# A change to a kernel

A Trainium2 kernel in raw Bass. Each change is traced through the code before it is run; then its result is given, and at the end why.

## The inputs

From the reference program:

~~~python
kernel_name = 'mk_prb_d2_jaxref_r8_631ba5'
~~~

The reference program's inputs, by name, type and shape:

~~~text
L0_attn_x: float32 [2, 1024, 128]
L0_attn_Wq: float32 [128, 128]
L0_attn_bq: float32 [128]
L0_attn_Wk: float32 [128, 128]
L0_attn_bk: float32 [128]
L0_attn_Wv: float32 [128, 128]
L0_attn_bv: float32 [128]
L0_attn_Wo: float32 [128, 128]
L0_attn_bo: float32 [128]
L0_ffn_Wr: float32 [8, 128]
L0_ffn_W1: float32 [8, 128, 512]
L0_ffn_b1: float32 [8, 512]
L0_ffn_W2: float32 [8, 512, 128]
L0_ffn_b2: float32 [8, 128]
L1_attn_Wq: float32 [1024, 128]
L1_attn_Wk: float32 [256, 128]
L1_attn_Wv: float32 [256, 128]
L1_attn_Wo: float32 [128, 1024]
L1_ffn_W_in: float32 [2040, 128]
L1_ffn_b_in: float32 [2040]
L1_ffn_W_out: float32 [128, 2040]
~~~

## The kernel

This version passes the check below. Parts that the changes do not touch are left out, as marked.

~~~python
import math
from contextlib import ExitStack
import numpy as np
import concourse.bass as bass
from concourse import mybir
ALU = mybir.AluOpType
ACT = mybir.ActivationFunctionType
AX = mybir.AxisListType
F32 = mybir.dt.float32
BF16 = mybir.dt.bfloat16
P = 128
B, S, D = 2, 1024, 128
NT = B * S // P
TB = S // P
# ... lines 15 to 35 left out
    def __init__(self, eng, sem, start=0):
        self.eng, self.sem, self.start, self.n = eng, sem, start, 0
# ... lines 38 to 43 left out
def wait(eng, sem, value):
    if not (isinstance(value, int) and value <= 0):
        eng.wait_ge(sem, value)
class Room:
    def __init__(self, nc, ctx, stage):
        self.nc, self.ctx, self.stage = nc, ctx, stage
    def sb(self, name, shape, dt=F32):
        return self.ctx.enter_context(self.nc.sbuf_tensor(f"{self.stage}_{name}", shape, dt))
    def ps(self, name, shape, dt=F32):
        return self.ctx.enter_context(self.nc.psum_tensor(f"{self.stage}_{name}", shape, dt))
    def sem(self, name):
        return self.ctx.enter_context(self.nc.semaphore(f"{self.stage}_{name}"))
# ... lines 56 to 73 left out
def project_layer0(nc, g):
    with ExitStack() as ctx:
# ... lines 76 to 105 left out
        with nc.Block() as block:
            @block.sync
            def _(sp):
                sp.dma_start(g.x[:, :, :], g.d_x.rearrange("b (j p) d -> p (b j) d", p=P)).then_inc(x_in, 16)
                for dst, src in ((g.ident, g.d_ident), (g.identb, g.d_identb), (wq, g.d_wq0), (wk, g.d_wk0),
                                 (wv, g.d_wv0), (wr, g.d_wr), (bq, g.d_bq0), (bk, g.d_bk0), (bv, g.d_bv0),
                                 (g.maskq, g.d_maskq), (g.maskk, g.d_maskk), (g.desc, g.d_desc)):
                    sp.dma_start(dst[:, :], src).then_inc(w_in, 16)
                sp.dma_start(g.w1[:, :, :], g.d_w1.rearrange("e d h -> d e h")).then_inc(g.experts_in, 16)
                sp.dma_start(g.w2[:, :, :, :], g.d_w2.rearrange("e (c p) d -> p e c d", p=P)).then_inc(g.experts_in, 16)
                sp.dma_start(g.b1[:, :, :], g.d_b1.rearrange("e (c p) -> p e c", p=P),
                             allow_slow_non_contiguous=True).then_inc(g.experts_in, 16)
                sp.wait_ge(low_ready, 2 * NCQ)
                sp.wait_ge(mid_ready, 2 * NCQ)
                for w, order in enumerate(((0, 1, 0, 1, 2, 0), (0, 0, 1, 1, 0, 2))):
                    for b in range(B):
                        for s, part in enumerate(order):
                            sp.dma_start(g.d_stack0[w, b, :, s * DH0:(s + 1) * DH0, :],
                                         parts[:, w, part, b * S:(b + 1) * S]).then_inc(saved, 16)
                sp.wait_ge(saved, 16 * 2 * B * 6)
            @block.vector
            def _(dve):
                dve.memset(g.ones[:, :], 1.0).then_inc(ones_ready, 1)
                dve.memset(g.onesb[:, :], 1.0).then_inc(ones_ready, 1)
                dve.memset(g.v0[:, :, :, :], 1.0).then_inc(ones_ready, 1)
                chain = Chain(dve, step)
                dve.wait_ge(x_in, 16)
                norm_rows(dve, chain, g.x, xn, stats, mv, rs, t1, var_ready, root_ready)
                dve.wait_ge(ones_ready, 3)
                for u in range(2 * NCQ):
                    w, c = u // NCQ, u % NCQ
                    cols = slice(c * CH, (c + 1) * CH)
                    dve.wait_ge(high_ready, 2 * (u + 1))
                    if u >= 2:
                        dve.wait_ge(low_ready, u - 1)
                    dve.tensor_tensor(rest[:, u % 2, :], full[:, u % 2, :], parts[:, w, 0, cols],
                                      ALU.subtract).then_inc(rest_ready, 1)
                    dve.wait_ge(mid_ready, u + 1)
                    dve.tensor_tensor(parts[:, w, 2, cols], rest[:, u % 2, :], parts[:, w, 1, cols],
                                      ALU.subtract).then_inc(low_ready, 1)
                for t in range(NT):
                    dve.wait_ge(v_ready, t + 1)
                    dst = g.v0[:, (t // TB) * H0:(t // TB + 1) * H0, t % TB, 0:DH0]
                    dve.tensor_copy(dst, ps_v[:, t % 2, 0:P].rearrange("p (h d) -> p h d", d=DH0)).then_inc(v_kept, 1)
                dve.wait_ge(r_ready, 1)
                dve.tensor_copy(g.logits[:, :, :], ps_r[:, :, :]).then_inc(v_kept, 1)
            @block.scalar
            def _(act):
                act.wait_ge(var_ready, 1)
                act.activation(rs[:, 1, :], rs[:, 0, :], ACT.Sqrt).then_inc(root_ready, 1)
                for c in range(NCQ):
                    act.wait_ge(turned, c + 1)
                    act.activation(g.xnT[:, c * CH:(c + 1) * CH], ps_t[:, c % 2, :], ACT.Copy).then_inc(xnT_ready, 1)
                act.wait_ge(w_in, 16 * 12)
                for u in range(2 * NCQ):
                    w, c = u // NCQ, u % NCQ
                    cols = slice(c * CH, (c + 1) * CH)
                    bias = (bq, bk)[w]
                    act.wait_ge(prod_ready, u + 1)
                    if u >= 2:
                        act.wait_ge(rest_ready, u - 1)
                    act.activation(full[:, u % 2, :], ps_p[:, u % 2, :], ACT.Identity,
                                   bias=bias[:, 0:1]).then_inc(high_ready, 1)
                    act.activation(parts[:, w, 0, cols], ps_p[:, u % 2, :], ACT.Identity,
                                   bias=bias[:, 0:1]).then_inc(high_ready, 1)
                    act.wait_ge(rest_ready, u + 1)
                    act.activation(parts[:, w, 1, cols], rest[:, u % 2, :], ACT.Copy).then_inc(mid_ready, 1)
            @block.tensor
            def _(pe):
# ... lines 175 to 199 left out
def attend_layer0(nc, g):
    with ExitStack() as ctx:
# ... lines 202 to 232 left out
        NU = len(UNITS)
# ... lines 234 to 242 left out
        def heads(eng, section):
            for n in range(NQ):
                section(n, 0, n)
            with eng.Fori(1, NH // NQ - 1) as i:
                for h in range(NQ):
                    section(i * NQ + h, i, h)
            for n in range(NH - NQ, NH + 1):
                section(n, n // NQ, n % NQ)
        with nc.Block() as block:
            @block.sync
            def _(sp):
                def load(n, h):
                    stacks = g.d_stack0.rearrange("w b h r n -> w (b h) r n")
                    sp.dma_start(q[0:ROWS0, h, :], stacks[0, bass.ds(n, 1)]).then_inc(qk_in[h], 16)
                    sp.dma_start(k[0:ROWS0, h, :], stacks[1, bass.ds(n, 1)]).then_inc(qk_in[h], 16)
                sp.wait_ge(blank, 2)
                for h in range(NQ):
                    load(h, h)
                with sp.Fori(1, NH // NQ) as i:
                    for h in range(NQ):
                        sp.wait_ge(col_ready, i * (NQ * CU) + (h - NQ + 1) * CU)
                        load(i * NQ + h, h)
            @block.gpsimd
            def _(pool):
                def values(n, p, first=False):
                    if not first:
                        pool.wait_ge(pv_done, n - 1)
                    src = g.v0.rearrange("p n j w -> p n (j w)")[:, bass.ds(n, 1), :]
                    pool.tensor_copy(v[:, p, :, 0:VW0], src.rearrange("p o (j w) -> p (o j) w", w=VW0)).then_inc(v_ready, 1)
                pool.wait_ge(blank, 3)
                values(0, 0, True)
                values(1, 1, True)
                with pool.Fori(1, NH // 2) as i:
                    values(i * 2, 0)
                    values(i * 2 + 1, 1)
            @block.tensor
            def _(pe):
                def row_unit(n, i4, h, unit, u):
# ... lines 281 to 283 left out
                    if u == 0:
                        pe.wait_ge(qk_in[h], i4 * 32 + 32)
                    wait(pe, row_read, unit - 1)
# ... lines 287 to 292 left out
                def pv(n, p, x):
                    bank = 0 if x == 1 else 1
                    if x == 0:
                        pe.wait_ge(v_ready, n + 1)
                        wait(pe, out_read, n)
# ... lines 298 to 312 left out
                def section(n, i4, h):
                    p = h % 2
                    rows = not (is_at(n, NH - 1) or is_at(n, NH))
                    ahead = iter(range(NU if rows else 0))
                    def rows_ahead(count):
                        for u in [u for _, u in zip(range(count), ahead)]:
                            nh = (h + 1) % NQ
                            row_unit(n + 1, i4 + (h + 1) // NQ, nh, row_base(n) + u, u)
                    if not is_at(n, NH):
                        wait(pe, col_read, n * CU - 1)
# ... lines 323 to 328 left out
                    for j in range(TB):
                        if not is_at(n, NH):
                            wait(pe, col_read, n * CU + j)
# ... lines 332 to 359 left out
                heads(pe, section)
            @block.scalar
            def _(act):
                def section(n, i4, h):
                    p = h % 2
                    if not is_at(n, NH):
                        act.wait_ge(col_ready, n * CU + 1)
                        act.activation(q[SHIFT0:SHIFT0 + NSH, h, :], ps_col[0:NSH, p, :], ACT.Copy).then_inc(col_read, 1)
                    for j in range(TB):
                        if not is_at(n, NH):
                            act.wait_ge(col_ready, n * CU + (j + 2))
                            if j == 0:
                                wait(act, pv_done, n - 1)
                            act.activation(prob[:, p, PO[j]:PO[j] + S - j * P], ps_col[:, (p + j + 1) % 2, 0:S - j * P],
                                           ACT.Exp, scale=SCALE).then_inc(col_read, 1)
                        if j == 5 and not is_at(n, 0):
                            act.wait_ge(pv_done, n)
                            if not is_at(n, 1):
                                act.wait_ge(row_ready, row_base(n - 1) + (2 if is_at(n, NH) else NU + 2))
                            act.activation(oT[:, :], ps_out[:, :], ACT.Copy).then_inc(out_read, 1)
                heads(act, section)
            @block.vector
            def _(dve):
                def peaks(n, p, base):
# ... lines 384 to 391 left out
                    wait(dve, col_ready, n * CU - (2 * CU - 1))
# ... lines 393 to 398 left out
                def keep(n, base):
                    wait(dve, kept, n)
# ... lines 401 to 408 left out
                    o = g.o0[:, bass.ds(b, 1), :, bass.ds((n % H0) * DH0, DH0)]
# ... lines 410 to 412 left out
                def section(n, i4, h):
                    rows = not (is_at(n, NH - 1) or is_at(n, NH))
                    if rows:
                        peaks(n + 1, 1 - h % 2, row_base(n))
                    if not is_at(n, 0):
                        keep(n - 1, row_base(n) + (NU if rows else 0))
# ... lines 419 to 426 left out
                heads(dve, section)
def run_experts(nc, g):
    with ExitStack() as ctx:
# ... lines 430 to 444 left out
        with nc.Block() as block:
            @block.sync
            def _(sp):
                sp.dma_start(g.win[:, :], g.d_win).then_inc(g.trees_in, 16)
                sp.dma_start(g.bin32[:, :], g.d_bin).then_inc(g.trees_in, 16)
                sp.dma_start(g.wout[:, 0:NCH - 1, :], g.d_wout[0:(NCH - 1) * P, :].rearrange(
                    "(c p) d -> p c d", p=P)).then_inc(g.trees_in, 16)
                sp.dma_start(g.wout[0:LASTW, NCH - 1, :], g.d_wout[(NCH - 1) * P:WIDTH, :]).then_inc(g.trees_in, 16)
            @block.tensor
            def _(pe):
                pe.wait_ge(w_in, 48)
                def second(c, e, first):
                    s = c * NE + e
                    pe.wait_ge(h_read, s * HC + HC)
                    if not (first and e < 2):
                        pe.wait_ge(y_read, (s - 1) * TC)
                    for t in range(TC):
                        for hc in range(HC):
                            m = pe.matmul(ps_y[:, e % 2, t, :], hid[:, e % 2, hc, t * P:(t + 1) * P],
                                          w2[:, e, hc, :], start=(hc == 0), stop=(hc == HC - 1))
                    m.then_inc(y_ready, 1)
                def chunk(c, first):
                    for e in range(NE):
                        for hc in range(HC):
                            if not (first and e == 0):
                                pe.wait_ge(h_read, (c * NE + e) * HC + (hc - 3))
                            pe.matmul(ps_h[:, hc, :], w1[:, e, hc * P:(hc + 1) * P],
                                      g.xnT[:, bass.ds(c * CH, CH)], start=True, stop=True).then_inc(h_ready, 1)
                        if e >= 1:
                            second(c, e - 1, first)
                    second(c, NE - 1, first)
                chunk(0, True)
                with pe.Fori(1, NCK) as c:
                    chunk(c, False)
            @block.scalar
            def _(act):
                act.wait_ge(exp_in, 1)
                act.activation(pr[:, :, :], ta[:, :, :], ACT.Exp).then_inc(exp_out, 1)
                act.wait_ge(w_in, 48)
                def chunk(c, first):
                    for e in range(NE):
                        for hc in range(HC):
                            s = (c * NE + e) * HC + hc
                            act.wait_ge(h_ready, s + 1)
                            if hc == 0 and not (first and e < 2):
                                act.wait_ge(y_ready, c * NE + (e - 1))
                            act.activation(hid[:, e % 2, hc, :], ps_h[:, hc, :], ACT.Gelu,
                                           bias=b1[:, e, hc:hc + 1]).then_inc(h_read, 1)
                chunk(0, True)
                with act.Fori(1, NCK) as c:
                    chunk(c, False)
            @block.vector
            def _(dve):
# ... lines 498 to 520 left out
                def chunk(c):
                    for e in range(NE):
                        for t in range(TC):
# ... lines 524 to 526 left out
                            a = acc[:, bass.ds(c * CH + t * P, P)]
                            w = comb[:, bass.ds(c * (TC * NE) + (t * NE + e), 1)]
# ... lines 529 to 535 left out
def project_layer1(nc, g):
    with ExitStack() as ctx:
        r = Room(nc, ctx, "p1")
# ... lines 539 to 598 left out
        NU = len(UNITS)
# ... lines 600 to 602 left out
        with nc.Block() as block:
            @block.sync
            def _(sp):
                for dst, src in ((wo[:, :], g.d_wo0), (bo[:, :], g.d_bo0), (b2[:, :], g.d_b2),
                                 (wv[:, :], g.d_wv1), (cos[:, :], g.d_cos), (sin[:, :], g.d_sin),
                                 (wqk[:, :, :], g.d_wqk1.rearrange("i (m o) -> i m o", o=P)),
                                 (wqk_rot[:, :, :], g.d_wqk1r.rearrange("i (m o) -> i m o", o=P)),
                                 (own[:, :, :], g.d_own.rearrange("p (m h) -> p m h", h=H1)),
                                 (quantile[:, :, :], g.d_quantile.rearrange("p (k i) -> p k i", i=TB))):
                    sp.dma_start(dst, src).then_inc(w_in, 16)
                sp.wait_ge(w_in, 16 * 10)
                for v, (b, m, half) in enumerate(UNITS):
                    sp.wait_ge(full_ready, v + 1)
                    cols = slice(half * CH, (half + 1) * CH)
                    if m < MQ:
                        dst = g.d_q1[b, m * P:(m + 1) * P, cols]
                    else:
                        dst = g.d_k1[b, (m - MQ) * P:(m - MQ + 1) * P, cols]
                    sp.dma_start(dst, full[:, v % NBUF, :]).then_inc(saved[v % NBUF], 16)
                for p in range(NBUF):
                    sp.wait_ge(saved[p], 16 * NU // NBUF)
            @block.tensor
            def _(pe):
# ... lines 626 to 734 left out
            @block.vector
            def _(dve):
# ... lines 737 to 785 left out
                spread, base, trial, floor = (g.search[:, :, kind, :] for kind in range(4))
# ... lines 787 to 793 left out
            @block.gpsimd
            def _(pool):
# ... lines 796 to 822 left out
            @block.scalar
            def _(act):
# ... lines 825 to 863 left out
                act.wait_ge(blank, 1)
                for s in range(NG):
                    keep_gram(s)
                    if s % 2 and s >= 3:
                        shorten(s // 2 - 1)
                for u in range(AHEAD - 1, NQU):
                    shorten(u)
                    if u >= 2 * MQ and u % MQ == 0:
                        keep_rows(u // MQ - 2)
                for group in range(2 * B - 2, 2 * B):
                    keep_rows(group)
                act.wait_ge(stat_ready, 1)
                act.activation(mu[:, :], ps_q[:, 0, NM:2 * NM], ACT.Copy).then_inc(mu_ready, 1)
                act.wait_ge(spot_ready, 1)
                act.activation(sd[:, :], var[:, :], ACT.Sqrt).then_inc(sd_ready, 1)
def attend_layer1(nc, g):
    with ExitStack() as ctx:
        r = Room(nc, ctx, "a1")
        NH = B * H1
        GRP = H1 // KV1
        ROUNDS = TOPK // 8
        COUNTS = 3
        NB = 16
        NSC = 4
        AIM = AIM1
        STEADY = 16.0
# ... lines 890 to 896 stand in the diff
        HALF = TB // 2
        CHUNKS = [(c, max(c, lo), lo + HALF) for lo in (HALF, 0) for c in range(lo + HALF)]
        TU = len(CHUNKS)
        EARLY_CHUNKS = 2 * HALF
        NTAL = COUNTS * TB
        PROJ = [(t // 3, t % 3) for t in range(6)] + [(0, 0), (0, 1)]
        assert TU % 2 == 0
        q = r.sb("q", [P, 2, S])
        k = r.sb("k", [P, 2, S])
        sc = r.sb("sc", [P, NSC, PW])
        below = r.sb("below", [P, PW])
        spare = r.sb("spare", [P, S])
        trash = r.sb("trash", [P, 2, S], BF16)
        kT = r.sb("kT", [P, 2, CH])
        v = r.sb("v", [P, 2, TB, VW1])
        oT = r.sb("oT", [P, S])
        wo = r.sb("wo", [VW1, H1, P + 1])
        short = r.sb("short", [P, PW], BF16)
        maskq = r.sb("maskq", [P, P], BF16)
        minus = r.sb("minus", [P, P], BF16)
        iota = r.sb("iota", [P, TB, NB])
        wide = r.sb("wide", [P, TB])
        wide_aim = r.sb("wide_aim", [P, TB])
        ceiling = r.sb("ceiling", [P, TB])
        limit = r.sb("limit", [P, TB])
        peak = r.sb("peak", [P, NSC, TB])
        search = r.sb("search", [P, 2, 2 + COUNTS, TB])
        gap = r.sb("gap", [P, TB])
        balance = r.sb("balance", [P, 2, COUNTS, TB])
        above2 = r.sb("above2", [P, COUNTS, TB])
# ... lines 927 to 929 left out
        square = r.sb("square", [P, TB])
        num = r.sb("num", [P, TB])
        den = r.sb("den", [P, TB])
        fac = r.sb("fac", [P, TB])
        low2 = r.sb("low2", [P, COUNTS, TB])
        far = r.sb("far", [P, COUNTS, TB])
        found2 = r.sb("found2", [P, TB])
        found = r.sb("found", [P, TB])
        sorted_ = r.sb("sorted", [P, TB, NB])
        hit = r.sb("hit", [P, TB, NB])
        picked = r.sb("picked", [P, TB, NB])
        hits = r.sb("hits", [P, TB])
        bad = r.sb("bad", [P, 4, TB])
        verdict = r.sb("verdict", [P, TB + 1])
        flag = r.sb("flag", [1, TB + 1], mybir.dt.int32)
        again = r.sb("again", [P, ROUNDS, 8])
        thr = r.sb("thr", [P, TB])
        cutoff = r.sb("cutoff", [P, 2, TB])
        rec = r.sb("rec", [P, TB])
        ps_s = r.ps("ps_s", [P, 2, S])
        ps_t = r.ps("ps_t", [P, 2, CH])
        ps_o = r.ps("ps_o", [P, 2, CH])
        ps_flag = ps_t[0:1, 0, 0:TB + 1]
        projected = [ps_o[:, x, 0:3 * (P + 1)].rearrange("p (t w) -> p t w", w=P + 1) for x in range(2)]
        qk_in = [r.sem(f"qk_in{i}") for i in range(2)]
        v_in = [r.sem(f"v_in{i}") for i in range(2)]
# ... lines 956 to 967 stand in the diff
            return n + 1 < NH, 0 <= n < NH, 1 <= n <= NH, 2 <= n <= NH + 1, 3 <= n <= NH + 2
        def sections(eng, section):
            for n in range(-1, NSC):
                section(n, n // NSC, n % NSC)
            with eng.Fori(1, NH // NSC - 1) as i:
                for h in range(NSC):
                    section(i * NSC + h, i, h)
            for n in range(NH - NSC, NH + 3):
                section(n, n // NSC, n % NSC)
        def columns(h, i):
            return sc[:, h % NSC, OFF[i]:OFF[i] + (i + 1) * P]
        def lows(i):
            return below[:, OFF[i]:OFF[i] + (i + 1) * P]
        spread, base, trials = search[:, :, 0, :], search[:, :, 1, :], search[:, :, 2:2 + COUNTS, :]
        with nc.Block() as block:
            @block.sync
            def _(sp):
                def load(n, p):
                    qs = g.d_q1.rearrange("b (h r) n -> (b h) r n", r=DH1)[bass.ds(n, 1)]
                    ks = g.d_k1.rearrange("b (h r) n -> (b h) r n", r=DH1)[bass.ds(n // GRP, 1)]
                    sp.dma_start(q[0:DH1, p, :], qs).then_inc(qk_in[p], 16)
                    sp.dma_start(k[0:DH1, p, :], ks).then_inc(qk_in[p], 16)
                def load_v(n, p):
                    vs = g.v1.rearrange("p n j w -> p n (j w)")[:, bass.ds(n // GRP, 1), :]
                    sp.dma_start(v[:, p, :, :].rearrange("p j w -> p (j w)"),
                                 vs.rearrange("p n w -> p (n w)")).then_inc(v_in[p], 16)
# ... lines 994 to 1018 left out
            @block.tensor
            def _(pe):
                def scores(n, i2, p, j):
                    i = TILE[j]
                    if j == 0:
                        pe.wait_ge(qk_in[p], i2 * 32 + 32)
                    wait(pe, s_kept, n * TB + (j - 1))
# ... lines 1026 to 1033 left out
                def turn(n, h, x):
# ... lines 1035 to 1039 left out
                    wait(pe, t_read, n * TU + (x - 1))
                    for a in range(hi - lo):
                        i, out = lo + a, ps_t[:, x % 2, a * P:(a + 1) * P]
                        pe.matmul(out, columns(h, i)[:, c * P:(c + 1) * P], g.ident[:, :], is_transpose=True,
# ... lines 1044 to 1047 left out
                def weigh(n, n2, p, x):
                    c, lo, hi = CHUNKS[x]
                    if x == 0:
                        wait(pe, x_kept, n * TB)
# ... lines 1052 to 1056 left out
                def project(n, t):
# ... lines 1058 to 1062 left out
                    weights = wo.rearrange("p h w -> p (h w)")[:, bass.ds((n % H1) * (P + 1), P + 1)]
                    m = pe.matmul(projected[x][:, a, :], oT[0:VW1, t * P:(t + 1) * P], weights, start=True, stop=True)
                    m.then_inc(proj_ready, 1)
                def section(n, i4, h):
                    ahead, _, _, gating, leaving = parts_of(n)
                    late = not isinstance(n, int) or n + 2 < NH
                    p1 = (h + 1) % 2
                    i2 = i4 * 2 + (h + 1) // 2
                    if gating:
                        pe.wait_ge(verdict_ready, n - 1)
                        wait(pe, t_read, (n - 2) * TU)
                        pe.matmul(ps_flag, g.ones[:, 0:1], verdict[:, :], start=True, stop=True).then_inc(flag_back, 1)
                    if is_at(n, -1):
                        scores(0, 0, 0, 0)
                        scores(0, 0, 0, 1)
                    if ahead:
                        scores(n + 1, i2, p1, 2)
                    if leaving:
                        for t in range(6):
                            project(n - 3, t)
                    if ahead:
                        scores(n + 1, i2, p1, 3)
                    if leaving:
                        project(n - 3, 6)
                        project(n - 3, 7)
                    if gating:
                        turn(n - 2, h + 2, 0)
                        turn(n - 2, h + 2, 1)
                    for x in range(TU):
                        if gating:
                            weigh(n - 2, i4 * 2 + h // 2 - 1, h % 2, x)
                            if x + 2 < TU:
                                turn(n - 2, h + 2, x + 2)
                        if ahead and x < HALF:
                            scores(n + 1, i2, p1, HALF + x)
                        if late and x in (9, 11):
                            scores(n + 2, i4 * 2 + (h + 2) // 2, 1 - p1, x // 2 - 4)
# ... lines 1100 to 1129 stand in the diff
                    i = TILE[s]
                    p = h % 2
                    if c == 0:
                        act.wait_ge(s_kept, n * TB + (s + 1))
                        if s == 0:
                            act.wait_ge(seeded, n + 1)
                    elif s == 0:
                        act.wait_ge(moved, n * (COUNTS - 1) + c)
                    u = c * TB + s
                    wait(act, tallied, n * NTAL + (u - 1))
                    act.activation(trash[:, u % 2, 0:(i + 1) * P], columns(h, i), ACT.Sign,
                                   scale=-1.0, bias=trials[:, p, c, i:i + 1],
                                   accum_out=balance[:, p, c, i:i + 1]).then_inc(tallied, 1)
                def gate(n, h, j):
                    i = TILE[j]
                    if j == 0:
                        act.wait_ge(cutoff_ready, n + 1)
                        wait(act, t_ready, n * TU)
                    act.activation(short[:, OFF[i]:OFF[i] + (i + 1) * P], columns(h, i), ACT.Relu, scale=-STEEP,
                                   bias=cutoff[:, h % 2, i:i + 1]).then_inc(gated, 1)
                def weights(n, x):
                    _, lo, hi = CHUNKS[x]
                    act.wait_ge(t_ready, n * TU + (x + 1))
                    wait(act, pv_done, n * TU + (x - 1))
                    w = (hi - lo) * P
                    act.activation(kT[:, x % 2, 0:w], ps_t[:, x % 2, 0:w], ACT.Exp).then_inc(t_read, 1)
                def copy_out(n):
                    act.wait_ge(pv_done, n * TU + TU)
                    wait(act, proj_ready, n * TB)
                    for x in range(2):
                        act.activation(oT[0:VW1, x * CH:(x + 1) * CH], ps_o[0:VW1, x, :], ACT.Copy).then_inc(oT_ready, 1)
                def section(n, i4, h):
                    _, counting, _, gating, leaving = parts_of(n)
                    for s in range(TB):
                        if counting:
                            count(n, h, 0, s)
                        if leaving and s == 1:
                            copy_out(n - 3)
                    if gating:
                        for j in range(HALF):
                            gate(n - 2, h + 2, j)
                    for s in range(TB):
                        if counting:
                            count(n, h, 1, s)
                        if gating and s % 2:
                            weights(n - 2, s // 2)
                    if gating:
                        for j in range(HALF, TB):
                            gate(n - 2, h + 2, j)
                        weights(n - 2, HALF)
                    for s in range(TB):
                        if counting:
                            count(n, h, 2, s)
                        if gating and s % 2:
                            weights(n - 2, HALF + 1 + s // 2)
                    if gating:
                        for x in range(2 * HALF + 1, TU):
                            weights(n - 2, x)
                act.wait_ge(blank, 3)
                sections(act, section)
            @block.vector
            def _(dve):
                def section(n, i4, h):
                    ahead, counting, sorting, gating, leaving = parts_of(n)
                    p, p1 = h % 2, (h + 1) % 2
                    hs, hg = h - 1, h + 2
                    made = [0]
                    lane = [0] * TB
                    def did(ins):
                        ins.then_inc(step, 1)
                        made[0] += 1
                        return made[0]
                    def after(number):
                        dve.wait_ge(step, number)
                    def here():
                        dve.sem_inc(step, 1)
                        made[0] += 1
                        after(made[0])
                    dve.sem_clear(step)
                    def tally():
                        dve.wait_ge(tallied, n * NTAL)
                        wides = wide[:, :].rearrange("p (c s) -> p c s", c=1).broadcast_to([P, COUNTS, TB])
                        after(did(dve.tensor_tensor(above2[:, :, :], wides, balance[:, p1, :, :], ALU.subtract)))
                    def split_tally():
                        did(dve.tensor_scalar(far[:, :, :], above2[:, :, :], LESS, 3.0e38, ALU.is_ge, ALU.mult))
                        after(did(dve.scalar_tensor_tensor(low2[:, :, :], above2[:, :, :], LESS, above2[:, :, :],
                                                           ALU.is_lt, ALU.mult)))
                        did(dve.tensor_reduce(found2[:, :], low2.rearrange("p c s -> p s c"), AX.X, ALU.max))
                        after(did(dve.tensor_tensor(far[:, :, :], far[:, :, :], trials[:, p1, :, :], ALU.add)))
                        dve.tensor_reduce(found[:, :], far.rearrange("p c s -> p s c"), AX.X,
                                          ALU.min).then_inc(found_ready, 1)
                        dve.wait_ge(found_ready, n)
                    def mark(i):
                        lane[i] = did(dve.scalar_tensor_tensor(lows(i), columns(hs, i), found[:, i:i + 1], columns(hs, i),
# ... lines 1224 to 1234 stand in the diff
                            m = dve.match_replace(buf, sorted_[:, i, 0:8], buf, -3.0e38)
                        else:
                            m = dve.max(sorted_[:, i, 8:16], buf)
                        lane[i] = did(m)
                    def keep_scores(j):
                        i = TILE[j]
                        if j == 0:
                            wait(dve, t_ready, (n - 2) * TU)
                        wait(dve, s_kept, (n + 1) * TB + j)
                        dve.wait_ge(s_ready, (n + 1) * TB + (j + 1))
                        shift = g.search.rearrange("p n k i -> p n (k i)")[:, bass.ds(n + 1, 1), 3 * TB + i:3 * TB + i + 1]
                        dve.tensor_scalar(columns(h + 1, i), ps_s[:, j % 2, 0:(i + 1) * P],
                                          shift.rearrange("p n i -> p (n i)"), None, ALU.subtract, ALU.max,
                                          accum_out=peak[:, (h + 1) % NSC, i:i + 1]).then_inc(s_kept, 1)
                    def flags():
                        dve.wait_ge(flag_back, n - 1)
                        return did(dve.tensor_scalar(flag[:, TB:TB + 1], ps_flag[:, TB:TB + 1], float(TB * P), None, ALU.add))
                    def do_again(i):
                        w = (i + 1) * P
                        dve.sem_clear(redo)
                        chain = Chain(dve, redo)
                        src = columns(hg, i)
                        chain(dve.max(again[:, 0, :], src))
                        for rd in range(1, ROUNDS):
                            chain(dve.match_replace(spare[:, 0:w], again[:, rd - 1, :], src, -3.0e38))
# ... lines 1260 to 1263 left out
                        chain(dve.tensor_scalar(columns(hg, i), columns(hg, i), top, None, ALU.subtract))
                    def judge(number):
                        after(number)
                        any_bad = dve.value_load(flag[0:1, TB:TB + 1], min_val=0, max_val=8 * TB * P)
                        with dve.If(any_bad > 0):
                            dve.sem_clear(redo)
# ... lines 1270 to 1278 left out
                    def shares(x):
                        lo, hi = ((0, 3), (3, 6), (6, 8))[x]
                        dve.wait_ge(proj_ready, (n - 3) * TB + hi)
                        here()
                        after(did(dve.reciprocal(rec[:, lo:hi], projected[PROJ[lo][0]][:, 0:hi - lo, P])))
                    def leave(x):
                        lo, hi = ((0, 3), (3, 6), (6, 8))[x]
                        out = g.x.rearrange("p (b t) d -> p b (t d)", b=B)
                        for t in range(lo, hi):
                            bank, a = PROJ[t]
                            xs = out[:, bass.ds((n - 3) // H1, 1), t * P:(t + 1) * P].rearrange("p b d -> p (b d)")
                            dve.scalar_tensor_tensor(xs, projected[bank][:, a, 0:P], rec[:, t:t + 1], xs, ALU.mult,
                                                     ALU.add).then_inc(x_kept, 1)
                    def reached(c):
                        dve.wait_ge(tallied, n * NTAL + (c + 1) * TB)
                        here()
                        return did(dve.tensor_tensor(reach[:, c, :], wide_aim[:, :], balance[:, p, c, :], ALU.subtract))
                    if is_at(n, -1):
                        did(dve.memset(q[DH1:P, :, :], 0.0))
                        did(dve.memset(k[DH1:P, :, :], 0.0))
                        after(made[0])
                        dve.sem_inc(blank, 3)
                        dve.wait_ge(table_in, 16 * 7)
                        after(did(dve.tensor_scalar(wide_aim[:, :], wide[:, :], AIM, None, ALU.add)))
                    def first_move():
                        dve.wait_ge(seeded, n + 1)
                        number = reached(0)
                        yield
                        after(number)
                        number = did(dve.reciprocal(fac[:, :], reach[:, 0, :]))
                        yield
                        after(number)
                        number = did(dve.tensor_tensor(fac[:, :], fac[:, :], spread[:, p, :], ALU.mult))
                        yield
                        after(number)
                        dve.scalar_tensor_tensor(trials[:, p, 1, :], fac[:, :], -4.0 * AIM, base[:, p, :],
                                                 ALU.mult, ALU.add).then_inc(moved, 1)
                        yield
                        dve.wait_ge(moved, n * (COUNTS - 1) + 1)
                        here()
                        did(dve.tensor_tensor(gap[:, :], trials[:, p, 0, :], trials[:, p, 1, :], ALU.subtract))
                    def second_move():
                        number = reached(1)
                        yield
                        after(number)
                        number = did(dve.tensor_tensor(dc[:, :], reach[:, 1, :], reach[:, 0, :], ALU.subtract))
                        yield
                        after(number)
                        did(dve.tensor_tensor(square[:, :], dc[:, :], dc[:, :], ALU.mult))
                        number = did(dve.tensor_tensor(cross[:, :], gap[:, :], dc[:, :], ALU.mult))
                        yield
                        after(number)
                        number = did(dve.scalar_tensor_tensor(den[:, :], square[:, :], 4.0 * STEADY, reach[:, 1, :],
                                                              ALU.add, ALU.mult))
                        did(dve.scalar_tensor_tensor(num[:, :], cross[:, :], 0.25 * AIM / STEADY, spread[:, p, :],
                                                     ALU.mult, ALU.add))
                        yield
                        after(made[0])
                        did(dve.reciprocal(fac[:, :], den[:, :]))
                        number = did(dve.scalar_tensor_tensor(num[:, :], reach[:, 1, :], -2.0 * AIM, num[:, :],
                                                              ALU.add, ALU.mult))
                        yield
                        after(number)
                        number = did(dve.tensor_tensor(fac[:, :], fac[:, :], num[:, :], ALU.mult))
                        yield
                        after(number)
                        dve.scalar_tensor_tensor(trials[:, p, 2, :], fac[:, :], 8.0 * STEADY, trials[:, p, 1, :],
                                                 ALU.mult, ALU.add).then_inc(moved, 1)
                    first = first_move() if counting else iter(())
                    second = second_move() if counting else iter(())
# ... lines 1349 to 1354 stand in the diff
                        keep_scores(0)
                        keep_scores(1)
                    if gating:
                        judge(flagged)
                        after(made[0])
                        cut_off()
                    if leaving:
                        shares(0)
                        shares(1)
                        leave(0)
                        leave(1)
                    if sorting:
                        mark(5)
                    next(first, None)
                    if ahead:
                        keep_scores(2)
                    next(first, None)
                    if sorting:
                        mark(4)
                    next(first, None)
                    if sorting:
                        mark(3)
                    next(first, None)
                    if leaving:
                        shares(2)
                        leave(2)
                    if sorting:
                        mark(2)
                        sort(5, 0)
# ... lines 1384 to 1389 stand in the diff
                        sort(5, 1)
                        sort(4, 1)
                    if ahead:
                        keep_scores(3)
                    if sorting:
                        sort(5, 2)
                        sort(3, 0)
                        sort(4, 2)
                        sort(3, 1)
                        sort(2, 0)
                    if ahead:
                        keep_scores(4)
                    if sorting:
                        sort(3, 2)
                        sort(7, 0)
                        sort(2, 1)
                    next(second, None)
                    if sorting:
                        sort(7, 1)
                    next(second, None)
                    if ahead:
                        keep_scores(5)
                    next(second, None)
                    if sorting:
                        sort(2, 2)
                    next(second, None)
                    if sorting:
                        sort(1, 0)
                    next(second, None)
                    if sorting:
                        sort(0, 0)
                    next(second, None)
                    if sorting:
                        sort(1, 1)
                    for _ in second:
                        pass
                    if sorting:
                        sort(7, 2)
                    if ahead:
                        keep_scores(6)
                    if sorting:
# ... lines 1431 to 1433 left out
                    if ahead:
                        keep_scores(7)
                    if sorting:
# ... lines 1437 to 1439 left out
                        number = did(dve.tensor_tensor(hit[:, :, :], iota[:, :, :], rank, ALU.is_equal))
                        sort(6, 2)
                        after(made[0])
                        did(dve.tensor_reduce(hits[:, :], hit[:, :, :], AX.X, ALU.add))
                        number = did(dve.tensor_tensor(picked[:, :, :], hit[:, :, :], sorted_[:, :, :], ALU.mult))
                        did(dve.tensor_scalar(bad[:, 0, :], peak[:, hs % NSC, :], FAR, None, ALU.is_ge))
                        after(made[0])
                        number = did(dve.tensor_reduce(thr[:, :], picked[:, :, :], AX.X, ALU.add))
                        did(dve.scalar_tensor_tensor(bad[:, 1, :], peak[:, hs % NSC, :], -FAR, bad[:, 0, :],
                                                     ALU.is_le, ALU.add))
                        after(made[0])
                        after(did(dve.scalar_tensor_tensor(bad[:, 2, :], thr[:, :], 0.0, hits[:, :],
                                                           ALU.is_le, ALU.subtract)))
                        after(did(dve.tensor_tensor(bad[:, 3, :], bad[:, 2, :], limit[:, :], ALU.min)))
                        after(did(dve.tensor_tensor(verdict[:, 0:TB], bad[:, 3, :], bad[:, 1, :], ALU.add)))
                        dve.tensor_reduce(verdict[:, TB:TB + 1], verdict[:, 0:TB], AX.X, ALU.add).then_inc(verdict_ready, 1)
                    if made[0]:
                        after(made[0])
                sections(dve, section)
                dve.wait_ge(x_kept, NH * TB)
def walk_trees(nc, g):
    with ExitStack() as ctx:
# ... lines 1462 to 1482 left out
        with nc.Block() as block:
            @block.sync
            def _(sp):
                sp.wait_ge(bias_ready, 4)
                for part in range(3):
                    sp.dma_start(bins[part:part + 1, :], binp[0:1, part, :]).then_inc(w_in, 16)
                sp.wait_ge(w_in, 48)
            @block.gpsimd
            def _(pool):
                def tile(t, p, first):
                    if not first:
                        pool.wait_ge(l_ready, t * 2 - 2)
                    pool.tensor_copy(xt[:, p, :], g.xnT[:, bass.ds(t * P, P)]).then_inc(x_ready, 1)
                tile(0, 0, True)
                tile(1, 1, True)
                with pool.Fori(1, NT // 2) as i:
                    tile(i * 2, 0, False)
                    tile(i * 2 + 1, 1, False)
            @block.tensor
            def _(pe):
# ... lines 1503 to 1545 left out
            @block.scalar
            def _(act):
# ... lines 1548 to 1572 left out
            @block.vector
            def _(dve):
# ... lines 1575 to 1581 left out
                def walk(t, p):
# ... lines 1583 to 1588 left out
                    for d in range(DEPTH):
                        lo, nx = 2 ** d - 1, 2 ** (d + 1) - 1
                        here = path[:, :, lo:lo + 2 ** d]
                        kids = path[:, :, nx:nx + 2 ** (d + 1)].rearrange("p a (n k) -> p a n k", k=2)
                        chain(dve.tensor_tensor(kids[:, :, :, 1], here, dec[:, :, lo:lo + 2 ** d], ALU.mult))
                        m = dve.tensor_tensor(kids[:, :, :, 0], here, kids[:, :, :, 1], ALU.subtract)
# ... lines 1595 to 1601 left out
                def add(t):
                    dve.wait_ge(f_ready, t + 1)
                    xs = g.x.rearrange("p t d -> p (t d)")[:, bass.ds(t * P, P)]
# ... lines 1605 to 1617 left out
def build_program(nc, g):
    with ExitStack() as ctx:
# ... lines 1620 to 1631 left out
        g.search = r.sb("search", [P, B * H1, 4, TB])
# ... lines 1633 to 1657 left out
def kernel(L0_attn_x, L0_attn_Wq, L0_attn_bq, L0_attn_Wk, L0_attn_bk, L0_attn_Wv, L0_attn_bv, L0_attn_Wo,
# ... lines 1659 to 1684 left out
    for _ in range(60):
# ... lines 1686 to 1726 left out
~~~

## The check

Each version is built for the chip and then run in the instruction-level simulator with its race detector on. The run must end, and the outputs must be finite and agree with the reference within bounds. A version can fail by a data race, a semaphore race, a deadlock, NaN or inf, wrong values, a read of memory that it has not written, or a refusal by the build. The simulator fills memory that was never written with NaN and refuses most reads of bytes that still belong to an earlier tile.

## Change 1, to the kernel above

~~~diff
--- before.py
+++ after.py
@@ -890,7 +890,6 @@
         LESS = 2 * TOPK - 0.25
         STEEP = 2.0 ** 60
         FAR = 80.0
-        EARLY = 2
         PW = sum((i + 1) * P for i in range(TB))
         OFF = [sum((a + 1) * P for a in range(i)) for i in range(TB)]
         TILE = [TB - 1 - j for j in range(TB)]
@@ -956,12 +955,11 @@
         table_in, blank = r.sem("table_in"), r.sem("blank")
         s_ready, s_kept, step = r.sem("s_ready"), r.sem("s_kept"), r.sem("step")
         seeded, tallied, moved = r.sem("seeded"), r.sem("tallied"), r.sem("moved")
-        found_ready, kinds, marked = r.sem("found_ready"), r.sem("kinds"), r.sem("marked")
+        found_ready = r.sem("found_ready")
         verdict_ready, flag_back, redo = r.sem("verdict_ready"), r.sem("flag_back"), r.sem("redo")
         cutoff_ready, gated = r.sem("cutoff_ready"), r.sem("gated")
         t_ready, t_read, pv_done = r.sem("t_ready"), r.sem("t_read"), r.sem("pv_done")
         oT_ready, proj_ready, x_kept, out_done = r.sem("oT_ready"), r.sem("proj_ready"), r.sem("x_kept"), r.sem("out_done")
-        tick = r.sem("tick")
         def parts_of(n):
             if not isinstance(n, int):
                 return True, True, True, True, True
@@ -1100,30 +1098,6 @@
                 pe.wait_ge(blank, 3)
                 pe.wait_ge(table_in, 16 * 7)
                 sections(pe, section)
-            @block.gpsimd
-            def _(pool):
-                def seed(n, p):
-                    pool.tensor_copy(search[:, p, 0:3, :], g.search.rearrange("p n k i -> p n (k i)")[
-                        :, bass.ds(n, 1), 0:3 * TB].rearrange("p n (k i) -> p (n k) i", i=TB)).then_inc(seeded, 1)
-                def section(n, i4, h):
-                    ahead, _, sorting, _, _ = parts_of(n)
-                    if sorting:
-                        pool.sem_clear(tick)
-                        wait(pool, marked, (n - 1) * EARLY)
-                        pool.wait_ge(found_ready, n)
-                        pool.sem_inc(tick, 1)
-                        pool.wait_ge(tick, 1)
-                        for j in range(EARLY):
-                            i = TILE[j]
-                            pool.tensor_scalar(lows(i), columns(h - 1, i), found[:, i:i + 1], None,
-                                               ALU.is_le).then_inc(kinds, 1)
-                            if j == 0 and ahead:
-                                seed(n + 1, (h + 1) % 2)
-                            pool.wait_ge(kinds, (n - 1) * EARLY + (j + 1))
-                            pool.tensor_tensor(lows(i), columns(h - 1, i), lows(i), ALU.mult).then_inc(marked, 1)
-                    elif ahead:
-                        seed(n + 1, (h + 1) % 2)
-                sections(pool, section)
             @block.scalar
             def _(act):
                 def count(n, h, c, s):
@@ -1224,11 +1198,7 @@
                                                                ALU.is_le, ALU.mult))
                     def sort(i, stage):
                         buf = lows(i)
-                        if stage == 0 and i >= TB - EARLY:
-                            dve.wait_ge(marked, (n - 1) * EARLY + (TB - i))
-                            here()
-                        else:
-                            after(lane[i])
+                        after(lane[i])
                         if stage == 0:
                             m = dve.max(sorted_[:, i, 0:8], buf)
                         elif stage == 1:
@@ -1349,6 +1319,10 @@
                     if sorting:
                         tally()
                         split_tally()
+                    if ahead:
+                        start = g.search.rearrange("p n k i -> p n (k i)")[:, bass.ds(n + 1, 1), 0:3 * TB]
+                        dve.tensor_copy(search[:, p1, 0:3, :],
+                                        start.rearrange("p n (k i) -> p (n k) i", i=TB)).then_inc(seeded, 1)
                     if gating:
                         flagged = flags()
                     if ahead:
@@ -1384,6 +1358,8 @@
                         mark(1)
                         sort(4, 0)
                         mark(0)
+                        mark(7)
+                        mark(6)
                     for _ in first:
                         pass
                     if sorting:
~~~

### Trace

1. Hunks in order.
 - Constants: `EARLY` goes.
 - Semaphores: `kinds`, `marked` and `tick` go; `found_ready` stays.
 - The whole `@block.gpsimd` goes. It carried `seed` (writes `search[:, p, 0:3, :]`, increments `seeded`) and the marking of `lows(7)` and `lows(6)` (reads `found` and `columns(h - 1, i)`).
 - `sort`: stage 0 for i = 7, 6 now uses `after(lane[i])` instead of `marked` plus `here()`.
 - DVE section: a `tensor_copy` into `search[:, p1, 0:3, :]` with `.then_inc(seeded, 1)`, after `split_tally()`.
 - DVE section: `mark(7)` and `mark(6)` after `mark(0)`.

2. Names. Printed code uses `marked`, `kinds`, `tick` and `EARLY` only in removed lines. `EARLY_CHUNKS` is a separate name built from `HALF`. Lines 994 to 1018, 1431 to 1433 and 1437 to 1439 are left out and cannot be checked for them.

3. Waits removed with the Pool block: `marked`, `found_ready`, `tick` and `kinds`. Only Pool and `sort` waited on `marked`; only Pool waited on `kinds` and `tick`. `found_ready` is still incremented by the last instruction of `split_tally` and awaited by DVE with value n. The remaining consumers of Pool's work are `act.wait_ge(seeded, n + 1)` and `dve.wait_ge(seeded, n + 1)`.

4. Count of `seeded`. At n = -1, `ahead` is true, so DVE seeds head 0 and the value is 1; ACT's `count(0, ...)` in section 0 needs 1. Section 0 seeds head 1, value 2; section 1 needs 2. A middle trip n = 8 seeds head 9, value 10, and section 9 needs 10. Section NH-2 seeds NH-1, value NH, which section NH-1 needs. Section NH-1 is not ahead and adds nothing. All increments come from DVE in program order, and the Trainium skill gives VectorE a strict FIFO queue. Could a later increment stand in for an earlier one? DVE's value can be n+2 while ACT waits for n+1, but increment n+2 comes after increment n+1 on one queue, with waits between. The count holds.

5. Slot of the seed. At n = -1, h = 3 and p1 = 0; the consumer in section 0 uses p = 0. At n = 0, p1 = 1; section 1 uses p = 1. In the loop h carries the same parity as n, since NSC = 4. The shape is `[P, 1, 24]` rearranged to `[P, 3, 8]` against `search[:, p1, 0:3, :]`, also `[P, 3, 8]`: spread, base and first trial. TB = 8 makes 3*TB = 24. The source index n+1 reaches at most NH-1, inside `[P, B * H1, 4, TB]`. Both operands are F32 in SBUF, legal for VectorE. The register-offset form matches the one in `keep_scores`.

6. Does the seed overwrite live values of head n-1, which used the same slot? ACT reads `trials[:, p, c]` as bias in `count(n-1, ...)`. `tally` waits `tallied >= n * NTAL`, all 24 counts of each head through n-1, before the seed. DVE reads all three trials in `split_tally`, and that add is wrapped in `after(did(...))`. The reduce and `found_ready` wait follow.
 The moves of section n-1 also read the slot. `fac * spread` is awaited by number; the write of trial 1 reads base, then `moved` is awaited. The `gap` subtraction and the `num` instruction reading spread are `did` operations covered by the closing `after(made[0])`. The last move writes trial 2 and increments only `moved`; ACT's third count waits for it, and `tallied` brings that back to DVE. Closed against each reader.

7. Is the seed visible to DVE's own reads? The Trainium skill warns that same-engine read-after-write on VectorE needs a semaphore. `first_move` of head n+1 starts with `seeded >= n + 2` in its own numbering, then `reached(0)` waits on `tallied` and runs `here()`. Spread, base and trial 0 are read after that. For head 0 the same wait is `seeded >= 1`. The RAW is covered.

8. Source `g.search` is filled in an earlier stage; `keep_scores` reads its fourth row on the same engine. Nothing printed in this stage writes it. These two reads do not conflict.

9. `mark(7)` and `mark(6)`. Each is one `scalar_tensor_tensor(lows(i), columns(hs, i), found..., columns(hs, i), is_le, mult)`, the same values as Pool's comparison followed by multiplication. `found` is ready through `dve.wait_ge(found_ready, n)`. `columns(hs, i)` was written in section n-2; ACT's `s_kept` wait precedes its counts, and DVE's `tallied` wait inherits that order. At n = NH there is no `keep_scores`, but `tallied >= NH * NTAL` still supplies it. The column slots for n+1, n, n-1 and n-2 are distinct modulo 4, so the current keeps do not overwrite hs.

10. WAR on `lows(7)` and `lows(6)`: previous sorts are all `did`, and `if made[0]: after(made[0])` ends each section. `found` now has only DVE readers, drained at the same point before the next reduce. Both inputs of `mark` are the same SBUF column range, so their start quadrants agree.

11. `sort(7, 0)` and the removed `here()`. Is `lane[7]` set before use? `mark(7)` runs before `sort(5, 1)`, while `sort(7, 0)` comes after `keep_scores(4)`. `sort(6, ...)` has its stage 2 printed near the end; earlier stages sit in left-out lines later than the marks. `after(lane[i])` waits until that mark completes. Later stages replace the lane number.

12. Could `here()` in the tail of `first` raise `step` while the two marks are in flight, letting `lane[7]` pass early? The sequencer increment may fire first, but `here()` immediately waits for `made[0]`, which needs every increment, marks included. At n = NH there is no such `here()`, and the engine increments arrive in order. Since `step` is cleared at each section start after the closing wait, stale values cannot satisfy it either. Neither case lets it through.

13. Deadlock. The seed at n = -1 follows only DVE's own `step` waits and the `table_in` wait. In section n it follows `tally`, which waits for ACT's head n-1. That work needs `moved` and `seeded` from section n-1, already issued. ACT's head n+1 seed comes before the moves of head n, creating no backward dependence. No cycle appears.

14. Weighing. The riskiest new access is the DVE copy over `search[:, p1, 0:3, :]`; `dve.wait_ge(tallied, n * NTAL)` with the `after` around the `far` add closes it. The moved marks are ordered by `lane[i]` and the section end. Printed lines show no fault, so a pass is expected, with slight doubt for left-out lines.

Verdict before the run: it passes the check (chance of passing: 95 in 100).

### Result

The version passed the check. It also gave the right result on a Trainium2 chip.

## Why change 1 passed

A near version failed with a data race:

~~~text
RaceCondition: Single-core race (core 0)
READ(a1_search) without proper synchronization with prior op WRITE(a1_search) which is Pool instruction #106, but this READ is only synchronized with Pool instructions through #104.
Prior Instruction I-9307 :  PL TensorCopy wait:S[a1_moved]>=2 out=[dt.float32@a1_search_set:[[80, 128], [1, 24]]] in=[dt.float32@g_search_set+64:[[1024, 128], [1, 24]]]  update:S[a1_seeded]++1
Current Instruction I-11215 : DVE TensorTensor out=[dt.float32@a1_far_set:[[24, 128], [1, 24]]] in=[dt.float32@a1_far_set:[[24, 128], [1, 24]], dt.float32@a1_search_set+16:[[80, 128], [1, 24]]] op=AluOpType.add  update:S[a1_step]++1
~~~

From that version to this one:

~~~diff
--- before.py
+++ after.py
@@ -1099,14 +1099,4 @@
                 pe.wait_ge(table_in, 16 * 7)
                 sections(pe, section)
-            @block.gpsimd
-            def _(pool):
-                def seed(n, p):
-                    wait(pool, moved, (n - 1) * (COUNTS - 1))
-                    pool.tensor_copy(search[:, p, 0:3, :], g.search.rearrange("p n k i -> p n (k i)")[
-                        :, bass.ds(n, 1), 0:3 * TB].rearrange("p n (k i) -> p (n k) i", i=TB)).then_inc(seeded, 1)
-                def section(n, i4, h):
-                    if parts_of(n)[0]:
-                        seed(n + 1, (h + 1) % 2)
-                sections(pool, section)
             @block.scalar
             def _(act):
@@ -1330,4 +1320,8 @@
                         tally()
                         split_tally()
+                    if ahead:
+                        start = g.search.rearrange("p n k i -> p n (k i)")[:, bass.ds(n + 1, 1), 0:3 * TB]
+                        dve.tensor_copy(search[:, p1, 0:3, :],
+                                        start.rearrange("p n (k i) -> p (n k) i", i=TB)).then_inc(seeded, 1)
                     if gating:
                         flagged = flags()
~~~

The place most easily broken is slot reuse in `search`. The seed for head n+1 goes into `search[:, p1, 0:3, :]`, the slot of head n-1, whose trials `split_tally` reads in the same section.

The near version shows the danger. Its Pool `seed` waited only on `moved`. Pool #106 carries `S[a1_moved]>=2`, which fits section 1 seeding head 2 into slot 0. `moved` reaches 2 once head 0's trials are written. It says nothing about DVE's later reading of them. The racing instruction is the `far` add: it reads `a1_search_set+16`, which is 2 x 8 elements into slot 0, the start of trial 0. The seed writes 24 elements from the slot's start, so trial 0 could already belong to head 2.

Here the copy stands on DVE after `split_tally()`, and that add is wrapped as `after(did(dve.tensor_tensor(far[:, :, :], far[:, :, :], trials[:, p1, :, :], ALU.add)))`. DVE waits for its completion before issuing the copy. ACT's bias reads of head n-1 are covered by `dve.wait_ge(tallied, n * NTAL)`. The new values reach ACT through `seeded`, and DVE's reads wait on `seeded` too.

The rule, that an overwrite must be ordered against the last reader, comes from the message and the code. The Trainium skill adds that a VectorE read-after-write needs a semaphore.

The moved marks are ordered by `after(lane[i])`.

The trace in hindsight. The forecast was right. Step 6 decided it: it names the slot's old readers, including the `far` add that raced in the near version, and the waits that cover them.

Step 13 is false in "That work needs `moved` and `seeded` from section n-1". ACT's head n-1 waits for `seeded` at n. Section m brings that semaphore to m+2, so the value comes from section n-2; only `moved` comes from section n-1. The absence of a cycle still follows.

Step 11 placed the earlier stages of `sort(6, ...)` in left-out lines, and step 2 left those lines open for removed names. The pass settles that no removed name breaks the build and that no fault there fails this check.

To carry over. When a refill of a two-slot buffer moves between engines, list every reader of the slot's old contents and find a wait on each reader's completion; a semaphore that counts the writes of those contents does not cover their last read.
